# A change to a kernel

A Trainium2 kernel in raw Bass. Each change is traced through the code before it is run; then its result is given, and at the end why.

## The inputs

The reference program's inputs, by name, type and shape:

~~~text
x: float32 [16, 64, 256]
ctx_2048: float32 [16, 64, 256]
mask_BxS2_bk0: bool [16, 64]
g_xattn: float32 [2]
g_ffn: float32 [2]
L0_xattn_w: float32 [256]
L0_xattn_u: float32 [256]
L0_ffn_w_gate_up: float32 [2048, 256]
L0_ffn_w_proj: float32 [256, 1024]
L1_ffn_weight: float32 [256, 256]
L1_ffn_weight_scale: float32 []
L1_ffn_bias: float32 [256]
~~~

## The kernel

This version passes the check below. Parts that the changes do not touch are left out, as marked.

~~~python
from contextlib import ExitStack
import concourse.bass as bass
from concourse import mybir
from concourse.alu_op_type import AluOpType as ALU
ACT = mybir.ActivationFunctionType
AX_X = mybir.AxisListType.X
F32 = mybir.dt.float32
BF16 = mybir.dt.bfloat16
FP16 = mybir.dt.float16
U16 = mybir.dt.uint16
U32 = mybir.dt.uint32
U8 = mybir.dt.uint8
P = 128
LN_EPS = 1e-5
RMS_EPS = 2.0 ** -23
GROUP = 64
SCALE_MIN = 1e-8
WARM_FIRST = 4
WARM_FFN = 10
WARM_LAST = 2
BONUS_CAP = 60.0
FP8_MAX = 448.0
FP8_SCALE_MIN = 1e-7
FP8_LEAST_NORMAL = 2.0 ** -6
FP8_MAGIC = 1.5 * 2.0 ** 20
MASKED = 1e30
def gated_blocks(nc, x, ctx_in, mask, g_xattn, g_ffn, w_decay, u_bonus, w_gate_up, w_proj,
                 w_lin, w_lin_scale, b_lin, out):
    B, T, C = x.shape
    H = w_proj.shape[1]
    NTOK = B * T
    TILES = NTOK // P
    CHUNKS = 2
    TPC = TILES // CHUNKS
    CT = TPC * P
    BPC = B // CHUNKS
    CH = C // P
    HT = H // P
    RG = 4
    PAIRS = 6
    PARTS = [(0, TPC, 2), (TPC, 2, 7), (TPC + 2, 2, 6)]
    PART_UNITS = [(0, HT), (HT, HT // 2), (HT + HT // 2, HT // 2)]
    UNITS = 2 * HT
    XT_COUNT = (CH, CH + 1, CH + 2)
    XT_BANK = (3, 7)
    MIX_BANK = (2, 3, 7)
    MSQ_BANK = (2, 7, 4)
    LAST_PART_BANKS = (6, 4)
    BLOCKS = [(0, 1), (1, 2), (3, 2), (5, 2), (7, 1)]
    LAST_BANKS = [(0, 0, 2), (1, 2, 2), (2, 4, 2), (3, 6, 1), (7, 7, 1)]
    GU_PAIRS = 4
    ROW_PAIRS = 2
    WSUM_BANK = (6, 4, 6, 4, 6, 0)
    DEN_BANK = (0, 1)
    NUM_BANK = 2
    assert (C, T, H, CT) == (256, 64, 1024, 512)
    with ExitStack() as ctx:
        def sb(name, shape, dt=F32):
            return ctx.enter_context(nc.sbuf_tensor(name, shape, dt))
        def sem(name):
            return ctx.enter_context(nc.semaphore(name))
        ps = ctx.enter_context(nc.psum_tensor("ps", [P, 8, 512], F32))
        wgu_b = nc.dram_tensor("wgu_b", (2 * H, C), BF16)
        wp_b = nc.dram_tensor("wp_b", (C, H), BF16)
# ... lines 65 to 82 left out
        t_row = sb("t_row", [P, CT])
        wu_rows = sb("wu_rows", [2, C])
        guard_rows = sb("guard_rows", [P, C])
        b_row = sb("b_row", [1, C])
        bg_row = sb("bg_row", [1, C])
        bias_bc = sb("bias_bc", [P, C])
        g_row = sb("g_row", [1, 8])
        ones_row = sb("ones_row", [1, P])
        ones_row_b = sb("ones_row_b", [1, T], BF16)
        masked_bias = sb("masked_bias", [P, 1])
        wu_cols = ps[:, 6, 0:2 * CH].rearrange("p (c k) -> p k c", k=2)
        wcol, ucol = wu_cols[:, 0, :], wu_cols[:, 1, :]
        gate_cols, wls_col = ps[:, 1, 4:8], ps[:, 1, 8:9]
        mask_ps = ps[:, 7, :]
        guard = sb("guard", [P, CH])
        exp_in = sb("exp_in", [P, 2 * CH])
        exp_out = sb("exp_out", [P, 2 * CH])
        diag = sb("diag", [P, CH, P])
        decay, gain = exp_out[:, 0:CH], exp_out[:, CH:2 * CH]
        bonus = sb("bonus", [P, CH])
        tg = sb("tg", [P, 4])
        dec = sb("dec", [P, CH, BPC * (T + 1)])
        kv = sb("kv", [P, CHUNKS * CH, 2, BPC, T + 1])
        sums = sb("sums", [P, CHUNKS * CH, 2, BPC, T + 1])
        ratio = sb("ratio", [P, 2, CHUNKS * CH, CT])
# ... lines 108 to 136 left out
        E = sb("E", [P, TILES, P])
        wls = sb("wls", [P, 1])
        wls_tg = sb("wls_tg", [P, 1])
        wl = sb("wl", [P, CH, C])
# ... lines 141 to 152 left out
        ET = wp_raw[:, 0, :]
# ... lines 154 to 169 left out
        in_wlin = sem("in_wlin")
        in_w = sem("in_w")
        in_u = sem("in_u")
        in_gates = sem("in_gates")
        gates_ps = sem("gates_ps")
        diag_ready = sem("diag_ready")
        gv_ready = sem("gv_ready")
# ... lines 177 to 186 left out
        const_ready = sem("const_ready")
# ... lines 188 to 194 left out
        tg_ready = sem("tg_ready")
        guard_zero = sem("guard_zero")
        guard_row = sem("guard_row")
# ... lines 198 to 278 left out
        ROW_GROUPS = [0, 2, 1, 3]
        QUANT_ORDER = (0, 1, 4, 2, 3, 5)
        def gu_bank(n, up):
            return 4 + 2 * (n % 2) + up if n < HT else 4 + (2 * (n - HT) + up) % 3
        def part_of(n):
            return 0 if n < HT else 1 + (n - HT) // (HT // 2)
        def added(n):
            return n - HT - part_of(n) + 1
        def tiles_of(q):
            return slice(PARTS[q][0], PARTS[q][0] + PARTS[q][1])
        def cols_of(q):
            return slice(PARTS[q][0] * P, (PARTS[q][0] + PARTS[q][1]) * P)
        def by_half(a):
            return a.rearrange("p (c t) -> p c t", c=CH)
        def block_cols(k):
            first, n = BLOCKS[k]
            return slice(CH * first * P, CH * (first + n) * P)
        def block_tokens(k):
            first, n = BLOCKS[k]
            return slice(first * P, (first + n) * P)
        block = ctx.enter_context(nc.Block())
        @block.sync
        def _(sp):
            for q in range(2):
                sp.dma_start(xs[:, 2 * q:2 * q + 2, :], x_t[:, 2 * q:2 * q + 2, :]).then_inc(in_x[q], 16)
            sp.dma_start(ctx_sb[:, 0:TPC, :], ctx_t[:, 0:TPC, :]).then_inc(in_ctx[0], 16)
            sp.dma_start(xs[:, TPC:TILES, :], x_t[:, TPC:TILES, :]).then_inc(in_x[2], 16)
            sp.dma_start(wgu_raw[:, 0, :, :], wgu_t[ROW_GROUPS[0]]).then_inc(in_wgu[0], 16)
            sp.dma_start(ctx_sb[:, TPC:TILES, :], ctx_t[:, TPC:TILES, :]).then_inc(in_ctx[1], 16)
            sp.dma_start(wgu_raw[:, 1, :, :], wgu_t[ROW_GROUPS[1]]).then_inc(in_wgu[1], 16)
            sp.dma_start(wlin_raw[:, :, :], wlin_t).then_inc(in_wlin, 16)
            def projection_in(p):
                for ht in range(4 * (p - GU_PAIRS), 4 * (p - GU_PAIRS) + 4):
                    o = (ht % 4) * C
                    sp.dma_start(wT[:, p, o:o + C], wp_b[:, ht * P:(ht + 1) * P], transpose=True).then_inc(in_wT[p], 16)
            sp.wait_ge(wp_cast, 16)
            projection_in(GU_PAIRS)
            for p in range(ROW_PAIRS, GU_PAIRS):
                g = ROW_GROUPS[p]
                sp.wait_ge(wgu_cast[p - ROW_PAIRS], 16)
                for a in range(CH):
                    sp.dma_start(wT[:, p, a * 512:(a + 1) * 512], wgu_b[g * 512:(g + 1) * 512, a * P:(a + 1) * P],
                                 transpose=True).then_inc(in_wT[p], 16)
            projection_in(GU_PAIRS + 1)
            for k, (bank, first, n) in enumerate(LAST_BANKS):
                sp.wait_ge(fin_ready, k + 1)
                sp.dma_start(out_t[:, first:first + n, :], res[:, first:first + n, :]).then_inc(out_done, 16)
            sp.wait_ge(out_done, 16 * len(LAST_BANKS))
        @block.gpsimd
        def _(pool):
            own = [0]
            def link(ins):
                own[0] += 1
                ins.then_inc(own_p, 1)
                pool.wait_ge(own_p, own[0])
# ... lines 334 to 340 left out
            pool.iota(t_row[:, :], pattern=[[0, BPC], [-1, T]], base=0, channel_multiplier=0,
                      allow_small_or_imprecise_dtypes=True)
            pool.memset(ones_row_b[:, :], 1.0)
            pool.memset(ones_row[:, :], 1.0).then_inc(const_ready, 1)
            pool.memset(kv.rearrange("p k w b t -> p (k w b) t")[:, :, 0:1], 0.0).then_inc(edges_ready, 1)
            def power_and_shift(stage, first, n, count):
                tiles = slice(first, first + n)
                pool.wait_ge(mv_ready[stage], count)
                link(pool.tensor_scalar(ve[:, stage, tiles], mv[:, stage, tiles, 1], LN_EPS, 1.0, ALU.add, ALU.mult))
                link(pool.tensor_tensor(rstd[:, stage, tiles], ve[:, stage, tiles], minus_half[:, 0:n], ALU.pow))
                link(pool.tensor_scalar(nmean[:, tiles], mv[:, stage, tiles, 0], -1.0, 0.0, ALU.mult, ALU.add))
                pool.tensor_tensor(shift[:, tiles], nmean[:, tiles], rstd[:, stage, tiles],
                                   ALU.mult).then_inc(rstd_ready[stage], 1)
            def power(stage, first, n, count):
                tiles = slice(first, first + n)
                pool.wait_ge(mv_ready[stage], count)
                link(pool.tensor_scalar(ve[:, stage, tiles], mv[:, stage, tiles, 1], LN_EPS, 1.0, ALU.add, ALU.mult))
                pool.tensor_tensor(rstd[:, stage, tiles], ve[:, stage, tiles], minus_half[:, 0:n],
                                   ALU.pow).then_inc(rstd_ready[stage], 1)
            def add_bias(k, q):
                pool.wait_ge(xn_ready[3], q + 1)
                pool.tensor_tensor(res[:, 2 * k:2 * k + 2, :], res[:, 2 * k:2 * k + 2, :],
                                   bias_bc[:, :].unsqueeze(1).broadcast_to([P, 2, C]), ALU.add).then_inc(resb_ready, 1)
# ... lines 364 to 366 left out
            pool.memset(masked_bias[:, :], -MASKED).then_inc(edges_ready, 1)
            pool.memset(ones_col[:, :], 1.0)
            pool.memset(E[:, :, :], 0.0).then_inc(edges_ready, 1)
            pool.wait_ge(in_x[2], 16)
            pool.dma_start(wp_b[:, :], w_proj).then_inc(wp_cast, 16)
            for p in range(ROW_PAIRS, GU_PAIRS):
                g = ROW_GROUPS[p]
                pool.dma_start(wgu_b_rows[g], wgu_rows[g]).then_inc(wgu_cast[p - ROW_PAIRS], 16)
            pool.wait_ge(tg_ready, 1)
            pool.tensor_tensor(wls_tg[:, :], wls[:, :], tg[:, 3:4], ALU.mult).then_inc(wls_ready, 1)
            pool.wait_ge(in_bias, 16)
            pool.tensor_scalar(bg_row[:, :], b_row[:, :], tg[0:1, 3:4], 0.0, ALU.mult, ALU.add).then_inc(bias_ready, 1)
            power_and_shift(0, TPC, TPC, 2)
            power_and_shift(1, 0, TPC, 1)
            def sum_squares(n):
                q = part_of(n)
                first = PART_UNITS[q][0]
                pool.wait_ge(sq_ready, n + 1)
                if n == first + 1:
                    pool.tensor_tensor(sqsum[:, q - 1, :], squares[first % 4], squares[n % 4], ALU.add).then_inc(sqsum_ready, 1)
                else:
                    pool.wait_ge(sqsum_ready, added(n - 1))
                    pool.tensor_tensor(sqsum[:, q - 1, :], sqsum[:, q - 1, :], squares[n % 4], ALU.add).then_inc(sqsum_ready, 1)
            def rms_power(q):
                pool.wait_ge(msq_ready, q + 1)
                pool.tensor_tensor(rinv[:, tiles_of(q)], msq[:, tiles_of(q)], minus_half[:, 0:PARTS[q][1]],
                                   ALU.pow).then_inc(rinv_ready, 1)
            def part_power(stage, q):
                power(stage, PARTS[q][0], PARTS[q][1], q + 1)
# ... lines 396 to 399 left out
            for n in (HT + 1, HT + 2, HT + 3):
                sum_squares(n)
            rms_power(1)
            part_power(2, 1)
            sum_squares(HT + 5)
            part_power(3, 0)
            pool.wait_ge(bias_in, 1)
            part_power(3, 1)
            add_bias(2, 1)
            add_bias(3, 2)
        @block.scalar
        def _(act):
            act.preload_act_table_set("exp_and_others")
            act.dma_start(g_row[:, 0:2], g_xattn.rearrange("(a c) -> a c", a=1)).then_inc(in_gates, 16)
            act.dma_start(g_row[:, 2:4], g_ffn.rearrange("(a c) -> a c", a=1)).then_inc(in_gates, 16)
            act.dma_start(g_row[:, 4:5], w_lin_scale.rearrange("(a c) -> a c", a=1)).then_inc(in_gates, 16)
            act.dma_start(wu_rows[0:1, :], w_decay.rearrange("(a c) -> a c", a=1)).then_inc(in_w, 16)
            act.dma_start(wu_rows[1:2, :], u_bonus.rearrange("(a c) -> a c", a=1)).then_inc(in_u, 16)
            act.dma_start(m_row[:, :, :, :], mask_t).then_inc(in_mask, 16)
            act.dma_start(b_row[:, :], b_lin.rearrange("(a c) -> a c", a=1)).then_inc(in_bias, 16)
            act.wait_ge(gates_ps, 1)
            act.activation(wls[:, :], wls_col, ACT.Copy)
            act.activation(tg[:, :], gate_cols, ACT.Tanh).then_inc(tg_ready, 1)
            act.wait_ge(guard_zero, 1)
            act.wait_ge(in_w, 16)
            act.activation(guard_rows[0:1, :], wu_rows[0:1, :], ACT.Relu).then_inc(guard_row, 1)
            act.preload_act_table_set("natural_log_exp_and_others")
            def power_first():
                act.wait_ge(eps_ready, 1)
                act.wait_ge(mv_ready[0], 1)
                act.activation(log_first[:, :], mv[:, 0, 0:TPC, 1], ACT.Ln, bias=ln_eps[:, 0:1]).then_inc(log_ready, 1)
                act.wait_ge(log_ready, 1)
                act.activation(rstd[:, 0, 0:TPC], log_first[:, :], ACT.Exp, scale=-0.5).then_inc(rstd_ready[0], 1)
            def gain_diagonals():
                act.wait_ge(ident_ready, 1)
                act.wait_ge(decay_exp, 1)
                for c in range(CH):
                    ins = act.activation(diag[:, c, :], ident[:, :], ACT.Copy, scale=gain[:, c:c + 1])
                ins.then_inc(diag_ready, 1)
            def decays(c):
                act.wait_ge(dec_0, 2)
                act.wait_ge(decay_exp, 1)
                act.activation(dec[:, c, :], dec[:, c, :], ACT.Copy, scale=decay[:, c:c + 1]).then_inc(dec_ready, 1)
            def mask_bits():
                act.wait_ge(in_mask, 16)
                act.activation(mb_row.rearrange("a i s m -> a (i s m)"), m_row.rearrange("a i s m -> a (i s m)"),
                               ACT.Copy).then_inc(mask_row, 1)
            def front_value(h, c):
                act.wait_ge(vT_ready, CH * h + c + 1)
                bank = c if h else 2 + c
                act.activation(ctxT[:, c, h * CT:(h + 1) * CT], ps[:, bank, :], ACT.Copy).then_inc(ctxT_ready, 1)
            def front_key(k):
                act.wait_ge(kT_ready, k + 1)
                act.activation(kv[:, k, 0, :, 1:T + 1], ps[:, k % CH, :].rearrange("p (b t) -> p b t", t=T),
                               ACT.Exp).then_inc(G_ready, 1)
            def invert(k):
                if k < CH:
                    act.wait_ge(wkv_ps, (1, 3)[k])
                    act.activation(den[:, k, :], ps[:, DEN_BANK[k], :], ACT.Ln).then_inc(ln_den, 1)
                else:
                    act.wait_ge(den_ready, k - CH + 1)
                    act.activation(den[:, k, :], den[:, k, :], ACT.Ln).then_inc(ln_den, 1)
                act.wait_ge(ln_den, k + 1)
                act.activation(den[:, k, :], den[:, k, :], ACT.Exp, scale=-1.0).then_inc(inv_ready, 1)
            def ln_apply(stage, first, n, count):
                act.wait_ge(rstd_ready[stage], count)
                for i in range(first, first + n):
                    ins = act.activation(xn[:, i, :], res[:, i, :], ACT.Identity, scale=rstd[:, stage, i:i + 1],
                                         bias=shift[:, i:i + 1])
                ins.then_inc(xn_ready_act, 1)
            def weights_in(p):
                act.wait_ge(wT_ps, p + 1)
                act.activation(wT[:, p, :], ps[:, 4:6, :].rearrange("p a b -> p (a b)"), ACT.Copy).then_inc(wT_ready, 1)
            def scales_in(n):
                act.wait_ge(wsum_ps, n + 1)
                bank = WSUM_BANK[n]
                act.activation(wscale[:, QUANT_ORDER[n], :], ps[:, bank:bank + 2, :].rearrange("p a b -> p (a b)"), ACT.Copy,
                               scale=1.0 / GROUP).then_inc(wsc_raw, 1)
            def xn_high(g):
                act.wait_ge(xnT_ps, g + 1)
                if g < CH:
                    act.activation(xhi[:, 0, g, :], ps[:, 2 + g, :], ACT.Copy).then_inc(xhi_ready, 1)
                else:
                    o = (g - CH) * 2 * P
                    act.activation(xhi[:, 1, :, o:o + 2 * P], by_half(ps[:, XT_BANK[g - CH], :]), ACT.Copy).then_inc(xhi_ready, 1)
            def mask_in():
                act.wait_ge(edges_ready, 2)
                act.wait_ge(mask_ps_ready, 1)
                act.activation(mask_add.rearrange("p i m -> p (i m)"), mask_ps, ACT.Identity, scale=MASKED,
                               bias=masked_bias[:, 0:1]).then_inc(mask_ready, 1)
            def linear_weight():
                act.wait_ge(wlT_ps, 1)
                act.wait_ge(wls_ready, 1)
                act.activation(wl[:, :, :].rearrange("p c o -> p (c o)"), ps[:, 3, :], ACT.Copy, scale=wls_tg[:, 0:1])
                act.activation(wl_parts[:, 0, :, :].rearrange("p c o -> p (c o)"), ps[:, 3, :], ACT.Copy,
                               scale=wls_tg[:, 0:1]).then_inc(wl_f, 1)
            def bias_spread():
                act.wait_ge(bias_ps, 1)
                act.activation(bias_bc[:, :], ps[:, 2, 0:C], ACT.Copy).then_inc(bias_in, 1)
            power_first()
            act.wait_ge(cols_ready, 2)
            act.activation(exp_out[:, :], exp_in[:, :], ACT.Exp).then_inc(decay_exp, 1)
            decays(0)
            gain_diagonals()
            act.wait_ge(edges_ready, 1)
            front_key(0)
            front_value(0, 0)
            decays(1)
            front_key(1)
            front_value(0, 1)
            mask_bits()
            invert(0)
            invert(1)
            weights_in(0)
            mask_in()
            front_value(1, 0)
            front_value(1, 1)
            weights_in(1)
            scales_in(0)
            ln_apply(0, TPC, TPC, 2)
            scales_in(1)
            linear_weight()
            bias_spread()
            ln_apply(1, 0, TPC, 1)
            front_key(CH)
# ... lines 525 to 529 left out
            scales_in(4)
            act.preload_act_table_set("silu_and_others")
            def silu(n):
                act.wait_ge(gate_ps, n + 1)
                if n >= 2:
                    act.wait_ge(h_ready, n - 1)
                act.activation(sil[:, n % 2, :], ps[:, gu_bank(n, 0), :], ACT.Silu).then_inc(sil_ready, 1)
            def square(n):
                act.wait_ge(h_ready, n + 1)
                if 4 <= n < HT + 3:
                    act.wait_ge(sq_used, n - 3)
                elif n == HT + 3:
                    act.wait_ge(msq_ps, 1)
                elif n >= HT + 4:
                    act.wait_ge(sqsum_ready, added(HT + 3))
                act.activation(squares[n % 4], hidden[n // HT][:, n % HT, :], ACT.Square).then_inc(sq_ready, 1)
            def project_weight(a):
                act.wait_ge(wq_ready, QUANT_ORDER.index(GU_PAIRS + a) + 1)
                act.activation(wpf[:, a, :], wT[:, GU_PAIRS + a, :], ACT.Copy, scale=tg[:, 2:3]).then_inc(wpf_ready, 1)
            def linear_middle():
                act.wait_ge(wl_rest, 1)
                act.activation(wl_parts[:, 1, :, :], wl_res[:, 0, :, :], ACT.Copy).then_inc(wl_mid, 1)
            def q_in(q):
                first, n, bank = PARTS[q]
                if q == 0:
                    for c in range(CH):
                        act.wait_ge(qT_ps, c + 1)
                        act.activation(qT[:, c, cols_of(q)], ps[:, bank + c, :], ACT.Copy).then_inc(qT_ready, 1)
                elif q == 1:
                    act.wait_ge(qT_ps, XT_COUNT[q])
                    act.activation(qT[:, :, cols_of(q)], by_half(ps[:, bank, :]), ACT.Copy).then_inc(qT_ready, 1)
                else:
                    for i in range(n):
                        act.wait_ge(qT_ps, XT_COUNT[q] + i)
                        act.activation(qT[:, :, (first + i) * P:(first + i + 1) * P], by_half(ps[:, LAST_PART_BANKS[i], 0:CH * P]),
                                       ACT.Copy).then_inc(qT_ready, 1)
            def softmax_exp(q):
                act.wait_ge(scs_ready, q + 1)
                for s in range(2):
                    r = slice(64 * s, 64 * s + 64)
                    act.activation(E[r, tiles_of(q), 64 * s:64 * s + 64], scs[r, tiles_of(q), :], ACT.Exp).then_inc(E_ready, 1)
            def attn_in(q):
                first, n, bank = PARTS[q]
                act.wait_ge(ET_ps, q + 1)
                act.activation(ET[:, cols_of(q)], ps[:, bank + (q == 0), 0:n * P], ACT.Copy).then_inc(ET_ready, 1)
            def xn3_in(q, c=0):
                first, n, bank = PARTS[q]
                if q == 0:
                    act.wait_ge(xn3T_ps, c + 1)
                    act.activation(xn3T[:, c, cols_of(q)], ps[:, bank + c, :], ACT.Copy).then_inc(xn3T_ready, 1)
                else:
                    act.wait_ge(xn3T_ps, XT_COUNT[q])
                    act.activation(xn3T[:, :, cols_of(q)], by_half(ps[:, bank, :]), ACT.Copy).then_inc(xn3T_ready, 1)
            for n in range(UNITS):
                silu(n)
# ... lines 585 to 591 left out
                if n in (3, 6):
                    act.preload_act_table_set("natural_log_exp_and_others")
                    invert(1 + n // 3)
                    act.preload_act_table_set("silu_and_others")
                if n == 7:
                    xn_high(CH)
# ... lines 598 to 600 left out
                if n == HT + 3:
                    q_in(0)
                    square(n)
                    act.preload_act_table_set("natural_log_exp_and_others")
                    softmax_exp(0)
                    act.preload_act_table_set("silu_and_others")
                if n == HT + 4:
                    attn_in(0)
# ... lines 609 to 611 left out
            def rms_last():
                act.wait_ge(eps_ready, 1)
                act.wait_ge(msq_ps, 3)
                act.activation(log_msq[:, :], ps[:, MSQ_BANK[2], 0:PARTS[2][1]], ACT.Ln, scale=1.0 / H,
                               bias=rms_eps[:, 0:1]).then_inc(log_ready, 1)
                act.wait_ge(log_ready, 2)
                act.activation(rinv[:, tiles_of(2)], log_msq[:, :], ACT.Exp, scale=-0.5).then_inc(rinv_ready, 1)
            def power_last(stage):
                act.wait_ge(mv_ready[stage], 3)
                act.activation(log_var[:, stage - 2, :], mv[:, stage, tiles_of(2), 1], ACT.Ln,
                               bias=ln_eps[:, 0:1]).then_inc(log_ready, 1)
                act.wait_ge(log_ready, stage + 1)
                act.activation(rstd[:, stage, tiles_of(2)], log_var[:, stage - 2, :], ACT.Exp,
                               scale=-0.5).then_inc(rstd_ready[stage], 1)
            square(UNITS - 1)
            act.preload_act_table_set("natural_log_exp_and_others")
            rms_last()
            softmax_exp(1)
# ... lines 630 to 641 left out
            for k in range(1, len(BLOCKS)):
                act.activation(by_half(xqe[:, block_cols(k)]), xn3T[:, :, block_tokens(k)], ACT.Copy,
                               scale=finv[:, 0:1]).then_inc(xqb_ready, 1)
            for k, (bank, first, n) in enumerate(LAST_BANKS):
                act.wait_ge(lin_ps, k + 1)
                act.activation(res[:, first:first + n, :].rearrange("p i c -> p (i c)"), ps[:, bank, 0:n * C],
                               ACT.Copy).then_inc(fin_ready, 1)
        @block.tensor
        def _(pe):
            def spread_gates():
                pe.wait_ge(const_ready, 1)
                pe.wait_ge(in_gates, 48)
                pe.matmul(ps[:, 1, 4:9], ones_row[0:1, :], g_row[0:1, 0:5], start=True, stop=True).then_inc(gates_ps, 1)
            def spread_columns():
                pe.wait_ge(in_w, 16)
                pe.wait_ge(in_u, 16)
                for c in range(CH):
                    mm = pe.matmul(ps[:, 6, 2 * c:2 * c + 2], wu_rows[0:2, c * P:(c + 1) * P], ident[0:2, 0:2],
                                   start=True, stop=True)
                mm.then_inc(cols_ps, 1)
            def spread_mask():
                pe.wait_ge(mask_row, 1)
                for half in range(2):
                    mm = pe.matmul(ps[64 * half:64 * half + 64, 7, :], ones_row_b[0:1, :], mb_row[0:1, :, half, :],
                                   start=True, stop=True)
                mm.then_inc(mask_ps_ready, 1)
            def front_values(h, c):
                pe.wait_ge(in_ctx[h], 16)
                if h > 0:
                    pe.wait_ge(ln_den, c + 1)
                bank = c if h else 2 + c
                for i in range(TPC):
                    t = pe.transpose(ps[:, bank, i * P:(i + 1) * P],
                                     ctx_sb[:, h * TPC + i, c * P:(c + 1) * P], ident[:, :])
                t.then_inc(vT_ready, 1)
            def bonus_first(k, w):
                if w == 0:
                    pe.wait_ge(diag_ready, 1)
                    pe.wait_ge(G_ready, k + 1)
                else:
                    pe.wait_ge(gv_ready, 1)
                    pe.wait_ge(ctxT_ready, 1)
                bank = NUM_BANK if w else DEN_BANK[k]
                pe.matmul(ps[:, bank, :], diag[:, k, :], kv[:, k, w, :, 1:T + 1], start=True, stop=False, skip_group_check=True)
            def sums_added(k, w):
                pe.wait_ge(scan_ready, 2 * k + w + 1)
                bank = NUM_BANK if w else DEN_BANK[k]
                pe.matmul(ps[:, bank, :], ident[:, :], sums[:, k, w, :, 0:T], start=False, stop=True,
                          skip_group_check=True).then_inc(wkv_ps, 1)
            def decay_row(h, c):
                if h == 0:
                    if c == 0:
                        pe.wait_ge(guard_row, 1)
                    if c == 1:
                        pe.wait_ge(tg_ready, 1)
                else:
                    pe.wait_ge(ctxT_ready, CH * h + c + 1)
                pe.matmul(ps[:, c, :], guard_rows[:, c * P:(c + 1) * P], t_row[:, :],
                          start=True, stop=False, skip_group_check=True)
            def front_keys(h, c):
                if h == 0:
                    pe.wait_ge(xn_ready[0], 1)
                else:
                    pe.wait_ge(xn_ready_act, 1)
                for i in range(TPC):
                    mm = pe.matmul(ps[:, c, i * P:(i + 1) * P], xn[:, h * TPC + i, c * P:(c + 1) * P], ident[:, :],
                                   start=False, stop=(i == TPC - 1), skip_group_check=True)
                mm.then_inc(kT_ready, 1)
            def weight_transposes(p):
                pe.wait_ge(in_wgu[p], 16)
                if p > 0:
                    pe.wait_ge(wT_ready, p)
                for a in range(2):
                    for i in range(4):
                        t = pe.transpose(ps[:, 4 + a, i * P:(i + 1) * P], wgu_raw[:, p, i, a * P:(a + 1) * P], ident[:, :])
                t.then_inc(wT_ps, 1)
            def weight_sums(n):
                p = QUANT_ORDER[n]
                pe.wait_ge(wabs_ready, n + 1)
                bank = WSUM_BANK[n]
                if n == 0:
                    pe.wait_ge(mask_ready, 1)
                    pe.wait_ge(cols_ready, 2)
                if n >= 2:
                    pe.wait_ge(wsc_raw, n - 1)
                if n == PAIRS - 1:
                    pe.wait_ge(G_ready, CHUNKS * CH)
                for a in range(2):
                    mm = pe.matmul(ps[:, bank + a, :], group_ones[:, :], wabs[:, p, a * 512:(a + 1) * 512],
                                   start=True, stop=True)
                mm.then_inc(wsum_ps, 1)
            def spread_greatest():
                pe.wait_ge(amax_ready, 1)
                pe.transpose(ps[:, 4, 0:P], amax1[:, :].broadcast_to([P, P]), ident[:, :]).then_inc(aspread_ps, 1)
            def y_back(q):
                first, n, _ = PARTS[q]
# ... lines 738 to 754 left out
            def first_half_xT():
                pe.wait_ge(wl_f, 1)
                pe.wait_ge(bias_in, 1)
                pe.wait_ge(xn_ready_act, 2)
                for c in range(CH):
                    for i in range(TPC):
                        t = pe.transpose(ps[:, 2 + c, i * P:(i + 1) * P], xn[:, i, c * P:(c + 1) * P], ident[:, :])
                    t.then_inc(xnT_ps, 1)
            def second_half_xT(g):
                pe.wait_ge(res_ready[1], 2 + g)
                pe.wait_ge(xn_ready[1], 1 + g)
                for c in range(CH):
                    for i in range(2):
                        o = c * 2 * P + i * P
                        t = pe.transpose(ps[:, XT_BANK[g], o:o + P], xn[:, TPC + 2 * g + i, c * P:(c + 1) * P], ident[:, :])
                t.then_inc(xnT_ps, 1)
# ... lines 771 to 872 left out
            def square_sums(q, src, first, last):
                bank = MSQ_BANK[q]
                for i in range(2):
                    for o in (i * P, 2 * P + i * P):
                        mm = pe.matmul(ps[:, bank, i:i + 1], src[:, o:o + P], ones_col[:, :],
                                       start=(first and i == 0 and o == 0), stop=last, skip_group_check=True)
                if last:
                    mm.then_inc(msq_ps, 1)
            def sums_second():
                pe.wait_ge(sqsum_ready, added(HT + 3))
                square_sums(1, sqsum[:, 0, :], True, True)
            def sums_third():
                pe.wait_ge(h_ready, UNITS)
                pe.wait_ge(sq_folded, 1)
                for i in range(2):
                    mm = pe.matmul(ps[:, MSQ_BANK[2], i:i + 1], sqsum[:, 1, i * P:(i + 1) * P], ones_col[:, :],
                                   start=(i == 0), stop=True, skip_group_check=True)
                mm.then_inc(msq_ps, 1)
            def scores(q):
# ... lines 892 to 904 left out
            def probs_back(q):
                first, n, bank = PARTS[q]
                pe.wait_ge(E_ready, 2 * (q + 1))
                if q > 0:
                    pe.wait_ge(sc_read, q + 1)
                for i in range(n):
                    t = pe.transpose(ps[:, bank + (q == 0), i * P:(i + 1) * P], E[:, first + i, :], ident[:, :])
                t.then_inc(ET_ps, 1)
            def attend(q):
                first, n, bank = PARTS[q]
                pe.wait_ge(sc_read, q + 1)
                pe.wait_ge(ET_ready, q + 1)
                for i in range(n):
                    b, o = (LAST_PART_BANKS[i], 0) if q == 2 else (bank + i // 2, (i % 2) * C)
                    mm = pe.matmul(ps[:, b, o:o + C], ET[:, (first + i) * P:(first + i + 1) * P],
                                   ctx_sb[:, first + i, :], start=True, stop=True)
                    if q == 2 or i == n - 1:
                        mm.then_inc(att_ps, 1)
            def linear_weight():
                pe.wait_ge(in_wlin, 16)
                pe.wait_ge(res_ready[1], 1)
                for c in range(CH):
                    for o in range(2):
                        t = pe.transpose(ps[:, 3, c * C + o * P:c * C + (o + 1) * P],
                                         wlin_raw[:, o, c * P:(c + 1) * P], ident[:, :])
                t.then_inc(wlT_ps, 1)
            def bias_back():
                pe.wait_ge(bias_ready, 1)
                pe.wait_ge(res_ready[1], 1)
                pe.matmul(ps[:, 2, 0:C], ones_row[0:1, :], bg_row[0:1, :], start=True, stop=True).then_inc(bias_ps, 1)
            def residual_back(k):
                bank, first, n = LAST_BANKS[k]
                if first < TPC:
                    pe.wait_ge(res_ready[3], 1)
                else:
                    pe.wait_ge(resb_ready, first // 2 - 1)
                pe.matmul(ps[:, bank, 0:n * C], ident[:, :], res[:, first:first + n, :].rearrange("p i c -> p (i c)"),
                          start=(first >= TPC), stop=False, skip_group_check=True)
            def bias_to(k):
                pe.wait_ge(res_ready[2], 2 + k)
                for i in range(2):
                    pe.matmul(ps[:, k, i * C:(i + 1) * C], ident[:, :], bias_bc[:, :], start=(i == 0), stop=False,
                              skip_group_check=True)
            def dummies(n, bank):
                for _ in range(n):
                    pe.matmul(ps[:, bank, :], warm[:, 0:P], warm[:, 0:512], start=True, stop=True)
            def keep_warm(n, bank, data):
                for _ in range(n):
                    pe.matmul(ps[:, bank, :], group_ones[:, :], data[:, 0, 0:512], start=True, stop=True)
            pe.wait_ge(warm_ready, 1)
            dummies(WARM_FIRST, 7)
            pe.wait_ge(ident_ready, 1)
            spread_gates()
            spread_columns()
            decay_row(0, 0)
            front_keys(0, 0)
            front_values(0, 0)
            decay_row(0, 1)
            front_keys(0, 1)
            front_values(0, 1)
            bonus_first(0, 0)
            sums_added(0, 0)
            bonus_first(0, 1)
            bonus_first(1, 0)
            sums_added(0, 1)
            sums_added(1, 0)
            weight_transposes(0)
            spread_mask()
            front_values(1, 0)
            front_values(1, 1)
            y_back(0)
            weight_transposes(1)
            pe.wait_ge(group_ready, 1)
            weight_sums(0)
            decay_row(1, 0)
            decay_row(1, 1)
            weight_sums(1)
            linear_weight()
# ... lines 983 to 1081 left out
        def _(dve):
            own = [0]
            def step(ins):
                own[0] += 1
                ins.then_inc(own_v, 1)
                return own[0]
            def after(count):
                dve.wait_ge(own_v, count)
            def ln_stats(stage, first, n):
                last = None
                for i in range(first, first + n):
                    if stage == 0 and i % 2 == 0 and i <= TPC:
                        dve.wait_ge(in_x[i // 2], 16)
                    now = step(dve.bn_stats(stats[:, i, :], res[:, i, :]))
                    if i > first:
                        after(last)
                        step(dve.bn_aggr(mv[:, stage, i - 1, :], stats[:, i - 1, :]))
                    last = now
                after(last)
                dve.bn_aggr(mv[:, stage, first + n - 1, :], stats[:, first + n - 1, :]).then_inc(mv_ready[stage], 1)
            def ln_apply(stage, first, n, count):
                dve.wait_ge(mv_ready[stage], count)
                dve.wait_ge(rstd_ready[stage], count)
                for i in range(first, first + n):
                    ins = dve.tensor_scalar(xn[:, i, :], res[:, i, :], mv[:, stage, i, 0:1], rstd[:, stage, i:i + 1],
                                            ALU.subtract, ALU.mult)
                    if i == first + n - 1 or (stage == 2 and first == PARTS[2][0]):
                        ins.then_inc(xn_ready[stage], 1)
            def wkv(k):
                h, c = k // CH, k % CH
                v = ctxT[:, c, h * CT:(h + 1) * CT].rearrange("p (b t) -> p b t", t=T)
                def scan(w):
                    return dve.tensor_tensor_scan(sums[:, k, w, :, :].rearrange("p b t -> p (b t)"), dec[:, c, :],
                                                  kv[:, k, w, :, :].rearrange("p b t -> p (b t)"), 0.0, ALU.mult, ALU.add)
                def bonus_added(w):
                    return dve.scalar_tensor_tensor(out=ratio[:, w, k, :].rearrange("p (b t) -> p b t", t=T),
                                                    in0=kv[:, k, w, :, 1:T + 1], scalar=gain[:, c:c + 1],
                                                    in1=sums[:, k, w, :, 0:T], op0=ALU.mult, op1=ALU.add)
                dve.wait_ge(G_ready, k + 1)
                if k < CH:
                    dve.wait_ge(dec_ready, c + 1)
                scan(0).then_inc(scan_ready, 1)
                dve.wait_ge(ctxT_ready, k + 1)
                gv = step(dve.tensor_tensor(kv[:, k, 1, :, 1:T + 1], kv[:, k, 0, :, 1:T + 1], v, ALU.mult))
                if k >= CH:
                    dve.wait_ge(scan_ready, 2 * k + 1)
                    bonus_added(0).then_inc(den_ready, 1)
                after(gv)
                scan(1).then_inc(scan_ready, 1)
                dve.wait_ge(scan_ready, 2 * k + 2)
                bonus_added(1).then_inc(Rv_ready, 1)
            def wkv_first():
                v = ctxT[:, 0, 0:CT].rearrange("p (b t) -> p b t", t=T)
                def scan(w):
                    dve.tensor_tensor_scan(sums[:, 0, w, :, :].rearrange("p b t -> p (b t)"), dec[:, 0, :],
                                           kv[:, 0, w, :, :].rearrange("p b t -> p (b t)"), 0.0, ALU.mult,
                                           ALU.add).then_inc(scan_ready, 1)
                dve.wait_ge(G_ready, 1)
                dve.wait_ge(dec_ready, 1)
                scan(0)
                dve.wait_ge(ctxT_ready, 1)
                dve.tensor_tensor(kv[:, 0, 1, :, 1:T + 1], kv[:, 0, 0, :, 1:T + 1], v, ALU.mult).then_inc(gv_ready, 1)
                dve.wait_ge(gv_ready, 1)
                scan(1)
            def wkv_out(k):
                dve.wait_ge(inv_ready, k + 1)
                if k == 0:
                    dve.wait_ge(wkv_ps, 2)
                    num = ps[:, NUM_BANK, :]
                else:
                    dve.wait_ge(Rv_ready, k)
                    num = y[:, k, :]
                dve.tensor_tensor(y[:, k, :], num, den[:, k, :], ALU.mult).then_inc(y_ready, 1)
# ... lines 1155 to 1166 left out
            def mix_out(q):
                dve.wait_ge(tg_ready, 1)
                dve.wait_ge(yT_ready, 2 + q)
                residual(1, PARTS[q][0], PARTS[q][1], MIX_BANK[q], lambda i: tg[:, 0:1], q + 1)
            def weights_abs(n):
                p = QUANT_ORDER[n]
                if p < ROW_PAIRS:
                    dve.wait_ge(wT_ready, p + 1)
                else:
                    dve.wait_ge(in_wT[p], 32 if p < GU_PAIRS else 64)
                dve.tensor_scalar(wabs[:, p, :].bitcast(U16), wT[:, p, :].bitcast(U16), 0x7FFF, None,
                                  ALU.bitwise_and).then_inc(wabs_ready, 1)
            def quant(n):
                p, b = QUANT_ORDER[n], n % 2
                dve.wait_ge(wsc_raw, n + 1)
                after(step(dve.tensor_scalar(wscale[:, p, :], wscale[:, p, :], SCALE_MIN, None, ALU.max)))
                if n >= 2:
                    dve.wait_ge(wq_ready, n - 1)
                after(step(dve.tensor_tensor(wmask[:, b, :], wscale[:, p, :], wabs[:, p, :], ALU.subtract)))
                dve.tensor_tensor(wsign[:, b, :], wmask[:, b, :], wabs[:, p, :], ALU.is_lt)
                after(step(dve.tensor_tensor(wmask[:, b, :], wabs[:, p, :], wmask[:, b, :], ALU.add)))
                after(step(dve.tensor_tensor(wmask[:, b, :], wmask[:, b, :], wsign[:, b, :], ALU.mult)))
                dve.scalar_tensor_tensor(out=wT[:, p, :].bitcast(U32), in0=wT[:, p, :].bitcast(U32), scalar=sign_bits[:, 0:1],
                                         in1=wmask[:, b, :].bitcast(U32), op0=ALU.bitwise_and,
                                         op1=ALU.bitwise_or).then_inc(wq_ready, 1)
            def xn_low(g):
                dve.wait_ge(xhi_ready, g + 1)
                if g < CH:
                    dve.tensor_tensor(xlo[:, 0, g, :], ps[:, 2 + g, :], xhi[:, 0, g, :], ALU.subtract).then_inc(xlo_ready, 1)
                else:
                    o = (g - CH) * 2 * P
                    dve.tensor_tensor(xlo[:, 1, :, o:o + 2 * P], by_half(ps[:, XT_BANK[g - CH], :]), xhi[:, 1, :, o:o + 2 * P],
                                      ALU.subtract).then_inc(xlo_ready, 1)
            def ffn_mul(n):
                dve.wait_ge(sil_ready, n + 1)
                dve.wait_ge(up_ps, n + 1)
                dve.tensor_tensor(hidden[n // HT][:, n % HT, :], ps[:, gu_bank(n, 1), :], sil[:, n % 2, :],
                                  ALU.mult).then_inc(h_ready, 1)
            def mean_square(q):
                dve.wait_ge(msq_ps, q + 1)
                dve.tensor_scalar(msq[:, tiles_of(q)], ps[:, MSQ_BANK[q], 0:PARTS[q][1]], 1.0 / H, RMS_EPS, ALU.mult,
                                  ALU.add).then_inc(msq_ready, 1)
            def ffn_out(q):
                dve.wait_ge(rinv_ready, q + 1)
                dve.wait_ge(proj_ps, q + 1)
                residual(2, PARTS[q][0], PARTS[q][1], (0, 0, 1)[q], lambda i: rinv[:, i:i + 1], q + 1)
# ... lines 1213 to 1224 left out
            def softmax_out(q):
                tiles = tiles_of(q)
                dve.wait_ge(E_ready, 2 * (q + 1))
                after(step(dve.tensor_reduce(ssum[:, tiles], E[:, tiles, :], AX_X, ALU.add)))
                after(step(dve.reciprocal(sinv[:, tiles], ssum[:, tiles])))
                after(step(dve.scalar_tensor_tensor(out=scoef[:, tiles], in0=sinv[:, tiles], scalar=tg[:, 1:2],
                                                    in1=valid[:, tiles], op0=ALU.mult, op1=ALU.mult)))
            def attn_out(q):
                first, n, bank = PARTS[q]
                if q < 2:
                    dve.wait_ge(att_ps, q + 1)
                residual(3, first, n, bank if q < 2 else LAST_PART_BANKS, lambda i: scoef[:, i:i + 1], q + 1)
            def linear_rest():
                dve.wait_ge(wl_f, 1)
                dve.tensor_tensor(wl_res[:, 0, :, :], wl[:, :, :], wl_parts[:, 0, :, :], ALU.subtract).then_inc(wl_rest, 1)
            def linear_last():
                dve.wait_ge(wl_rest, 1)
                dve.wait_ge(wl_mid, 1)
                dve.tensor_tensor(wl_parts[:, 2, :, :], wl_res[:, 0, :, :], wl_parts[:, 1, :, :], ALU.subtract).then_inc(wl_ready, 1)
            def part_stats(stage, q):
                ln_stats(stage, PARTS[q][0], PARTS[q][1])
            def part_apply(stage, q):
                ln_apply(stage, PARTS[q][0], PARTS[q][1], q + 1)
            def squares_folded():
                dve.wait_ge(sqsum_ready, added(HT + 5))
                dve.wait_ge(sq_ready, UNITS - 1)
                after(step(dve.tensor_tensor(sqsum[:, 1, :], sqsum[:, 1, :], squares[(UNITS - 2) % 4], ALU.add)))
                dve.wait_ge(sq_ready, UNITS)
                after(step(dve.tensor_tensor(sqsum[:, 1, :], sqsum[:, 1, :], squares[(UNITS - 1) % 4], ALU.add)))
                dve.tensor_tensor(sqsum[:, 1, 0:2 * P], sqsum[:, 1, 0:2 * P], sqsum[:, 1, 2 * P:4 * P],
                                  ALU.add).then_inc(sq_folded, 1)
            def greatest(g):
                q = max(0, g - 1)
                first, n = 2 * g, 2
                dve.wait_ge(xn_ready[3], q + 1)
                return step(dve.tensor_reduce(amax[:, g:g + 1], xn[:, first:first + n, :].rearrange("p i c -> p (i c)"),
                                              AX_X, ALU.max, apply_absolute_value=True))
            dve.memset(sil[:, 1, 0:CT // 2], 0.0).then_inc(warm_ready, 1)
            dve.memset(guard_rows[:, :], 0.0).then_inc(guard_zero, 1)
# ... lines 1264 to 1270 left out
            last.then_inc(group_ready, 1)
            ln_stats(0, 0, TPC)
            dve.wait_ge(cols_ps, 1)
            n1 = step(dve.tensor_scalar(guard[:, :], wcol, 0.0, None, ALU.max))
            dve.tensor_scalar(exp_in[:, 0:CH], wcol, 0.0, None, ALU.min).then_inc(cols_ready, 1)
            after(n1)
            after(step(dve.tensor_tensor(bonus[:, :], ucol, guard[:, :], ALU.add)))
            dve.tensor_scalar(exp_in[:, CH:2 * CH], bonus[:, :], BONUS_CAP, -BONUS_CAP, ALU.min,
                              ALU.max).then_inc(cols_ready, 1)
            ln_apply(0, 0, TPC, 1)
            wkv_first()
            wkv(1)
            wkv_out(0)
            wkv_out(1)
            ln_stats(0, TPC, TPC)
            weights_abs(0)
            mix_out(0)
            weights_abs(1)
            ln_stats(1, 0, TPC)
            quant(0)
            weights_abs(2)
            weights_abs(3)
            quant(1)
            weights_abs(4)
            xn_low(0)
            xn_low(1)
            quant(2)
            for n in range(UNITS):
                ffn_mul(n)
                if n == 0:
                    weights_abs(5)
                if n == 1:
                    quant(3)
                if n == 2:
                    wkv(2)
                if n == 3:
                    quant(4)
                    wkv_out(2)
                    quant(5)
                if n == 5:
                    wkv(3)
                    wkv_out(3)
                if n == 6:
                    mix_out(1)
                    ln_stats(1, PARTS[1][0], 2)
                if n == 7:
                    part_apply(1, 1)
                    xn_low(CH)
                    mean_square(0)
                if n == 8:
                    ffn_out(0)
                    mix_out(2)
                    ln_stats(1, PARTS[2][0], 2)
                if n == 9:
                    part_stats(2, 0)
# ... lines 1326 to 1373 left out
            def exponent(k):
                if k == 0:
                    after(step(dve.tensor_scalar(by_half(xqe[:, block_cols(0)]), xn3T[:, :, block_tokens(0)], finv[:, 0:1], None,
                                                 ALU.mult)))
                else:
                    dve.wait_ge(xqb_ready, k)
                return step(dve.tensor_scalar(xqe[:, block_cols(k)].bitcast(U16), xqe[:, block_cols(k)].bitcast(U16), 0x7F80,
                                              None, ALU.bitwise_and))
            def rounder(k, e):
                after(e)
                return step(dve.tensor_scalar(xqm[:, block_cols(k)], xqe[:, block_cols(k)], FP8_LEAST_NORMAL, FP8_MAGIC,
                                              ALU.max, ALU.mult))
            def shifted(k, m):
                after(m)
                dve.scalar_tensor_tensor(out=by_half(xqt[:, block_cols(k)]), in0=xn3T[:, :, block_tokens(k)],
                                         scalar=finv[:, 0:1], in1=by_half(xqm[:, block_cols(k)]), op0=ALU.mult,
                                         op1=ALU.add).then_inc(xqt_ready, 1)
            def rounded(k):
                dve.wait_ge(xqt_ready, k + 1)
                dve.tensor_tensor(xq[:, :, block_tokens(k)], by_half(xqt[:, block_cols(k)]), by_half(xqm[:, block_cols(k)]),
                                  ALU.subtract).then_inc(xq_ready, 1)
# ... lines 1395 to 1407 left out
_INS = ['x', 'ctx_2048', 'mask_BxS2_bk0', 'g_xattn', 'g_ffn', 'L0_xattn_w', 'L0_xattn_u', 'L0_ffn_w_gate_up',
        'L0_ffn_w_proj', 'L1_ffn_weight', 'L1_ffn_weight_scale', 'L1_ffn_bias']
_OUTS = [((16, 64, 256), 'float32')]
def kernel(**inputs):
# ... lines 1412 to 1417 left out
    for name in _INS:
# ... lines 1419 to 1422 left out
        args.append(nc.dram_tensor(f"in_{name}_dram", a.shape, _mybir.dt.from_np(a.dtype), kind="ExternalInput").ap())
    for i, (shape, dtype) in enumerate(_OUTS):
        dt = _mybir.dt.from_np(_np.dtype(dtype))
        args.append(nc.dram_tensor(f"out_{i}_dram", shape, dt, kind="ExternalOutput").ap())
# ... lines 1427 to 1431 left out
~~~

## The check

Each version is built for the chip and then run in the instruction-level simulator with its race detector on. The run must end, and the outputs must be finite and agree with the reference within bounds. A version can fail by a data race, a semaphore race, a deadlock, NaN or inf, wrong values, a read of memory that it has not written, or a refusal by the build. The simulator fills memory that was never written with NaN and refuses most reads of bytes that still belong to an earlier tile. The race detector takes semaphore waits and drains, with what follows from them, as order. Queue order serves between TensorE's matmuls and transposes, except in the row-tile case below; on another engine it does not order a compute instruction's write after an earlier compute instruction's read, whatever the distance. It also counts as data races, when nothing orders them, two engines on one PSUM bank and 32-partition quadrant, reads included; two matmuls from different row tiles of one tiling mode into one bank and quadrant; and two Pool instructions in which different Q7 cores both read or both write the same 16 partitions, the cores being counted from each operand's start partition. A wait on an engine's compute instruction covers its earlier compute instructions. Most reads of SBUF or PSUM bytes last written under another tensor's name are refused, padding included.

## Change 1, to the kernel above

~~~diff
--- before.py
+++ after.py
@@ -15,7 +15,7 @@
 RMS_EPS = 2.0 ** -23
 GROUP = 64
 SCALE_MIN = 1e-8
-WARM_FIRST = 4
+WARM_FIRST = 5
 WARM_FFN = 10
 WARM_LAST = 2
 BONUS_CAP = 60.0
@@ -92,7 +92,7 @@
         masked_bias = sb("masked_bias", [P, 1])
         wu_cols = ps[:, 6, 0:2 * CH].rearrange("p (c k) -> p k c", k=2)
         wcol, ucol = wu_cols[:, 0, :], wu_cols[:, 1, :]
-        gate_cols, wls_col = ps[:, 1, 4:8], ps[:, 1, 8:9]
+        gate_cols, wls_col = ps[:, 6, 4:8], ps[:, 6, 8:9]
         mask_ps = ps[:, 7, :]
         guard = sb("guard", [P, CH])
         exp_in = sb("exp_in", [P, 2 * CH])
@@ -376,7 +376,7 @@
             pool.tensor_tensor(wls_tg[:, :], wls[:, :], tg[:, 3:4], ALU.mult).then_inc(wls_ready, 1)
             pool.wait_ge(in_bias, 16)
             pool.tensor_scalar(bg_row[:, :], b_row[:, :], tg[0:1, 3:4], 0.0, ALU.mult, ALU.add).then_inc(bias_ready, 1)
-            power_and_shift(0, TPC, TPC, 2)
+            power_and_shift(0, TPC, TPC, 3)
             power_and_shift(1, 0, TPC, 1)
             def sum_squares(n):
                 q = part_of(n)
@@ -409,21 +409,23 @@
             add_bias(3, 2)
         @block.scalar
         def _(act):
-            act.preload_act_table_set("exp_and_others")
+            act.preload_act_table_set("natural_log_exp_and_others")
+            act.dma_start(wu_rows[0:1, :], w_decay.rearrange("(a c) -> a c", a=1)).then_inc(in_w, 16)
+            act.dma_start(wu_rows[1:2, :], u_bonus.rearrange("(a c) -> a c", a=1)).then_inc(in_u, 16)
             act.dma_start(g_row[:, 0:2], g_xattn.rearrange("(a c) -> a c", a=1)).then_inc(in_gates, 16)
             act.dma_start(g_row[:, 2:4], g_ffn.rearrange("(a c) -> a c", a=1)).then_inc(in_gates, 16)
             act.dma_start(g_row[:, 4:5], w_lin_scale.rearrange("(a c) -> a c", a=1)).then_inc(in_gates, 16)
-            act.dma_start(wu_rows[0:1, :], w_decay.rearrange("(a c) -> a c", a=1)).then_inc(in_w, 16)
-            act.dma_start(wu_rows[1:2, :], u_bonus.rearrange("(a c) -> a c", a=1)).then_inc(in_u, 16)
             act.dma_start(m_row[:, :, :, :], mask_t).then_inc(in_mask, 16)
             act.dma_start(b_row[:, :], b_lin.rearrange("(a c) -> a c", a=1)).then_inc(in_bias, 16)
-            act.wait_ge(gates_ps, 1)
-            act.activation(wls[:, :], wls_col, ACT.Copy)
-            act.activation(tg[:, :], gate_cols, ACT.Tanh).then_inc(tg_ready, 1)
             act.wait_ge(guard_zero, 1)
             act.wait_ge(in_w, 16)
             act.activation(guard_rows[0:1, :], wu_rows[0:1, :], ACT.Relu).then_inc(guard_row, 1)
-            act.preload_act_table_set("natural_log_exp_and_others")
+            def gates():
+                act.preload_act_table_set("exp_and_others")
+                act.wait_ge(gates_ps, 1)
+                act.activation(wls[:, :], wls_col, ACT.Copy)
+                act.activation(tg[:, :], gate_cols, ACT.Tanh).then_inc(tg_ready, 1)
+                act.preload_act_table_set("natural_log_exp_and_others")
             def power_first():
                 act.wait_ge(eps_ready, 1)
                 act.wait_ge(mv_ready[0], 1)
@@ -509,6 +511,7 @@
             front_value(0, 1)
             mask_bits()
             invert(0)
+            gates()
             invert(1)
             weights_in(0)
             mask_in()
@@ -651,7 +654,7 @@
             def spread_gates():
                 pe.wait_ge(const_ready, 1)
                 pe.wait_ge(in_gates, 48)
-                pe.matmul(ps[:, 1, 4:9], ones_row[0:1, :], g_row[0:1, 0:5], start=True, stop=True).then_inc(gates_ps, 1)
+                pe.matmul(ps[:, 6, 4:9], ones_row[0:1, :], g_row[0:1, 0:5], start=True, stop=True).then_inc(gates_ps, 1)
             def spread_columns():
                 pe.wait_ge(in_w, 16)
                 pe.wait_ge(in_u, 16)
@@ -692,8 +695,7 @@
                 if h == 0:
                     if c == 0:
                         pe.wait_ge(guard_row, 1)
-                    if c == 1:
-                        pe.wait_ge(tg_ready, 1)
+                        pe.wait_ge(const_ready, 1)
                 else:
                     pe.wait_ge(ctxT_ready, CH * h + c + 1)
                 pe.matmul(ps[:, c, :], guard_rows[:, c * P:(c + 1) * P], t_row[:, :],
@@ -722,6 +724,7 @@
                 if n == 0:
                     pe.wait_ge(mask_ready, 1)
                     pe.wait_ge(cols_ready, 2)
+                    pe.wait_ge(tg_ready, 1)
                 if n >= 2:
                     pe.wait_ge(wsc_raw, n - 1)
                 if n == PAIRS - 1:
@@ -954,14 +957,14 @@
             pe.wait_ge(warm_ready, 1)
             dummies(WARM_FIRST, 7)
             pe.wait_ge(ident_ready, 1)
-            spread_gates()
+            decay_row(0, 0)
             spread_columns()
-            decay_row(0, 0)
+            decay_row(0, 1)
             front_keys(0, 0)
             front_values(0, 0)
-            decay_row(0, 1)
             front_keys(0, 1)
             front_values(0, 1)
+            spread_gates()
             bonus_first(0, 0)
             sums_added(0, 0)
             bonus_first(0, 1)
@@ -1281,8 +1284,9 @@
             wkv_first()
             wkv(1)
             wkv_out(0)
+            ln_stats(0, TPC, 2)
             wkv_out(1)
-            ln_stats(0, TPC, TPC)
+            ln_stats(0, TPC + 2, 2)
             weights_abs(0)
             mix_out(0)
             weights_abs(1)
@@ -1295,10 +1299,9 @@
             xn_low(0)
             xn_low(1)
             quant(2)
+            weights_abs(5)
             for n in range(UNITS):
                 ffn_mul(n)
-                if n == 0:
-                    weights_abs(5)
                 if n == 1:
                     quant(3)
                 if n == 2:
~~~

### Trace

1. Hunks in order.
- `WARM_FIRST` goes 4 to 5: one more dummy matmul into bank 7.
- `gate_cols`, `wls_col` move from bank 1 to bank 6, columns 4:9.
- Pool's `power_and_shift(0, TPC, TPC, 2)` now waits `mv_ready[0]` at 3.
- ACT: first table set is natural_log_exp; `w_decay`/`u_bonus` DMAs go first; the gate reads become `gates()`, called between `invert(0)` and `invert(1)`.
- `spread_gates` writes bank 6.
- `decay_row`: the `tg_ready` wait goes, a `const_ready` wait comes at h=0, c=0.
- `weight_sums(0)` gains a `tg_ready` wait.
- PE order: `decay_row(0, 0)`, columns, `decay_row(0, 1)`, keys and values, then `spread_gates`.
- DVE: `ln_stats(0, TPC, TPC)` splits into 2+2 around `wkv_out(1)`.
- DVE: `weights_abs(5)` goes before the UNITS loop.

2. Constants: B=16, T=64 gives NTOK 1024, TILES 8, TPC 4, CT 512. The dummies still wait `warm_ready`, and all write bank 7 from one engine. `spread_mask` later overwrites bank 7 with start=True from the same queue, so the extra dummy is inert.

3. Who writes the operands of `decay_row(0, 0)`? `guard_rows` is zeroed by DVE (`guard_zero`), then row 0 is written by the Relu, which waits `guard_zero` and `in_w` and increments `guard_row`. PE waits `guard_row` 1. `t_row` comes from Pool's iota, ahead of `pool.memset(ones_row...).then_inc(const_ready, 1)`. By the check's rule a wait on an engine's compute instruction covers its earlier compute instructions, so the new `pe.wait_ge(const_ready, 1)` closes `t_row`, including for `decay_row(0, 1)`, which follows on PE.

4. Did the dropped `tg_ready` wait protect anything in bank 1? It kept `decay_row(0, 1)`, start=True on bank 1, off the ACT reads of the gate columns. Those columns have left bank 1, and no printed access precedes this row there. Between it and `front_keys(0, 1)` PE writes bank 6 before, then banks 0 and 2. The Trainium skill's PSUM page says start clears written-bits of its own 2 KiB bank only, so bank 1's bits stay set and the keys (start=False) add to the decay row. Bank 0 likewise: `spread_columns` touches bank 6, not 0.

5. Bank 6: does `spread_gates` collide with DVE reading `wcol` and `ucol`? The DVE reads are `guard`, `exp_in[:, 0:CH]` and `bonus`, all before `ln_apply(0, 0, TPC, 1)`, which increments `xn_ready[0]` at its last tile. PE's `front_keys(0, 0)` waits `xn_ready[0]` 1 and precedes `spread_gates`. That wait covers the three reads. The start flag clears bits over columns 0:4 but nothing accumulates there, and the columns' data is already consumed.

6. ACT then reads bank 6 in `gates()` after `gates_ps`. Next PE writers: `bonus_first` and `sums_added` use banks 0, 1 and 2; `weight_transposes` use banks 4 and 5; `spread_mask` 7; `front_values(1, c)` 0 and 1. `y_back(0)`'s lines are left out, so its bank is not read off here. `weight_sums(0)` uses `WSUM_BANK[0]` = 6 and 7, and waits `tg_ready` 1, incremented by the Tanh, which also covers the `wls` Copy before it. Its `mask_ready` wait covers the same, since `mask_in` follows `gates()` on ACT. `spread_columns` (K=2) and `spread_gates` (K=1) both start at partition 0, hence one row tile.

7. Can moving the gates deadlock? PE's chain to `spread_gates`: `guard_row` needs DVE memset and a DMA. `cols_ps` follows, giving DVE's `cols_ready` 2. `xn_ready[0]` needs `rstd_ready[0]` 1 from ACT `power_first`, which needs `eps_ready` and `mv_ready[0]` 1. None needs `tg_ready`. `front_values` waits only `in_ctx[0]`. `spread_gates` waits `in_gates` 48, three DMAs of 16 each.
ACT reaches `gates()` after `invert(0)`, needing `wkv_ps` 1 from `sums_added(0, 0)`. That needs `scan_ready` 1 (DVE, after `G_ready` 1 and `dec_ready` 1), `diag_ready` and `G_ready`, all issued by ACT before `invert(0)`. PE has already passed `spread_gates`. `invert(1)` then needs `wkv_ps` 3, from PE without ACT's gates. The cycle does not close.

8. Consumers of a late `tg_ready`: Pool waits it before `wls_tg`, `bg_row` and `power_and_shift(0...)`. Pool's memsets and `wp_cast`/`wgu_cast` DMAs are already issued by then. DVE's `mix_out(0)` waits it too; by then `wkv_out(1)` has waited `inv_ready` 2, after `gates()` on ACT. No consumer feeds the gates.

9. `mv_ready[0]` by hand: tiles 0..3 give 1; tiles 4,5 give 2; tiles 6,7 give 3. At i=4, `i <= TPC` holds and `in_x[2]` 16 is waited, covering tiles 4..7; at i=6 the test fails and no wait is needed on the same engine. Pool at 3 reads `mv[:, 0, 4:8, 1]`, complete. A count of 2 would have been short. ACT's `power_first` and DVE's `ln_apply` wait 1, unchanged. `rstd_ready[0]`: ACT makes 1, Pool 2, and Pool's needs `mv_ready[0]` 3, which DVE issues after consuming 1, so no mixed increment can satisfy the first wait.

10. In each split call, `after(last)` precedes every `bn_aggr`: i=4 stats, i=5 stats, wait on 4's, aggregate 4, wait on 5's, aggregate 5 with the increment. `wkv_out(1)` between them issues no `step`, so `own_v` counts agree. `ln_stats(0, TPC+2, 2)` waits behind `inv_ready` 2, which ACT issues before its `ln_apply(0, TPC, TPC, 2)`; no cycle.

11. Tables: Relu runs under natural_log_exp; the Trainium skill on ScalarE says relu and copy are filler in every set. Tanh runs under `exp_and_others`, then natural_log_exp returns before `invert(1)`'s Ln and Exp. Every function has its set.

12. `weights_abs(5)` early: p=5, waits `in_wT[5]` 64, four SP transposes of 16. SP before them waits `wp_cast` and `wgu_cast`, from Pool DMAs issued before Pool's `tg_ready` wait. DVE issues nothing those need. `wabs_ready` still counts 0,1,2,3,4,5 in order, and `weight_sums(5)` waits 6. The declaration of `wabs` is left out, so sharing of its bytes cannot be seen; printed uses show slot 5 only here and in its sums and quant.

13. Moved ACT DMAs: `in_w` and `in_u` each have one producer and `in_gates` all three, so reordering alters no count. ACT's loss of the early `gates_ps` wait matters only if later reads leaned on it: `power_first` waits `eps_ready`, the diagonals `ident_ready`, `decays` `dec_0`, `front_key` `edges_ready`. Each has its own wait.

14. No fault follows from the printed lines. The riskiest new access is the gate matmul into bank 6 beside DVE's column reads, closed by `pe.wait_ge(xn_ready[0], 1)` in `front_keys(0, 0)`; its ACT side is closed by `pe.wait_ge(tg_ready, 1)` in `weight_sums`. The forecast is a pass, with the left-out `y_back` and aliasing lines as residue.

Verdict before the run: it passes the check (chance of passing: 88 in 100).

### Result

The version passed the check.

## Why change 1 passed

A near version failed with a data race:

~~~text
RaceCondition: Single-core race (core 0)
READ(t_row) without proper synchronization with prior op WRITE(t_row) which is Pool instruction #11, but this READ is only synchronized with Pool instructions through #7.
Prior Instruction I-96 :  PL Iota out=[dt.float32@t_row_set:[[512, 128], [1, 512]]] pattern=[[0, 8], [-1, 64]] base=0 channel_multiplier=0 
Current Instruction I-462 :  PE Matmult wait:S[guard_row]>=1 out=[dt.float32@ps_set:[[4096, 128], [1, 512]]] in=[dt.float32@t_row_set:[[512, 128], [1, 512]], dt.float32@guard_rows_set:[[256, 128], [1, 128]]] start_tensor_calc=True stop_tensor_calc=False tile_size=(128, 128) tile_position=(0, 0) 
~~~

From that version to this one:

~~~diff
--- before.py
+++ after.py
@@ -696,4 +696,5 @@
                     if c == 0:
                         pe.wait_ge(guard_row, 1)
+                        pe.wait_ge(const_ready, 1)
                 else:
                     pe.wait_ge(ctxT_ready, CH * h + c + 1)
~~~

The easiest place to break was the read of `t_row` in `decay_row(0, 0)`. Before the change, PE issued `spread_gates()` first. Its `pe.wait_ge(const_ready, 1)` stood ahead of every `decay_row`, and so ordered the matmul after Pool's iota without any wait in `decay_row` itself.

The change moves `spread_gates()` to after `front_values(0, 1)`, which takes that wait away from the front. The line added in `decay_row`, `pe.wait_ge(const_ready, 1)` under `if c == 0`, puts it back. `const_ready` is incremented by the memset of `ones_row`, issued after the iota, and by the stated check a wait on an engine's compute instruction covers its earlier compute instructions. `decay_row(0, 1)` follows on the same queue.

The near version differs only by lacking that line. Its message names the pair: I-96, the Iota writing `t_row` (Pool instruction #11), and I-462, the Matmult reading it, which waits only on `guard_row`. The read was ordered after Pool only through #7; that earlier order likely comes from `ident_ready`. `guard_row` follows the ACT Relu, which tells nothing of the iota. The effect of the near version on a chip is not run.

The trace in hindsight. The forecast was right, and step 3 decided it: it asks who writes `t_row`, and closes on the new `const_ready` wait, the one line whose absence made the near version race. Steps 4 to 6 close the move from bank 1 to bank 6, and steps 9 and 10 the count of 3 on `mv_ready[0]`; these hold when recounted. Step 6 left the bank of `y_back(0)` open and step 12 the bytes behind `wabs`, both on left-out lines; the pass settles them for the simulator only. The last step names the gate matmul in bank 6 as the riskiest access, where the near version shows `t_row` to be the place that broke.

To carry over. When a block is moved later on an engine's queue, list the waits it carried and check that each instruction now ahead of it still stands behind a wait, its own or an earlier one on that queue, that covers the operands those waits covered, such as `t_row` behind `const_ready`.
